# A change to a kernel

A Trainium2 kernel in Tile. Each change is traced through the code before it is run; then its result is given, and at the end why.

## The inputs

From the reference program:

~~~python
kernel_name = 'mk_conv_seq_d2_conv_nchw384_70bf76'
~~~

The reference program's inputs, by name, type and shape:

~~~text
x: float32 [8, 384, 32, 32]
L0_conv_w_qkv: float32 [1152, 384]
L0_conv_b_qkv: float32 [1152]
L0_conv_w_proj: float32 [384, 384]
L0_conv_b_proj: float32 [384]
L0_conv_g1: float32 [384]
L0_conv_beta1: float32 [384]
L0_conv_g2: float32 [384]
L0_conv_beta2: float32 [384]
L0_conv_w_fc1: float32 [1536, 384]
L0_conv_b_fc1: float32 [1536]
L0_conv_w_fc2: float32 [384, 1536]
L0_conv_b_fc2: float32 [384]
L1_conv_dw_w: float32 [384, 1, 7, 7]
L1_conv_dw_b: float32 [384]
L1_conv_ln_w: float32 [384]
L1_conv_ln_b: float32 [384]
L1_conv_w1: float32 [384, 1536]
L1_conv_b1: float32 [1536]
L1_conv_grn_gamma: float32 [1536]
L1_conv_grn_beta: float32 [1536]
L1_conv_w2: float32 [1536, 384]
L1_conv_b2: float32 [384]
~~~

## The kernel

This version passes the check below. Parts that the changes do not touch are left out, as marked.

~~~python
import heapq
from contextlib import ExitStack
import concourse.bass as bass
import concourse.tile as tile
from concourse import mybir
from concourse._compat import with_exitstack
from concourse.masks import make_identity
F32 = mybir.dt.float32
AF = mybir.ActivationFunctionType
ALU = mybir.AluOpType
AX = mybir.AxisListType
P = 128
B, C, H, W = 8, 384, 32, 32
N = H * W
CT = C // P
HEADS, HD = 8, 48
NP = HEADS // 2
HID = 4 * C
HT = HID // P
KS, PAD = 7, 3
HP, WP = H + 2 * PAD, W + 2 * PAD
NH = N // 2
# ... lines 23 to 75 left out
_WIDTHS = [
    ("bqk", 2 * CT), ("bv", NP), ("bproj", CT), ("g1", CT), ("beta1", CT), ("g2", CT), ("beta2", CT),
    ("bfc1", HT), ("bfc2", CT), ("dww", CT * KS * KS), ("dwb", CT), ("lnw", CT), ("lnb", CT),
    ("b1", HT), ("gamma", HT), ("gbeta", HT), ("b2", CT),
# ... lines 80 to 85 left out
class Flow:
    def __init__(self):
        self.now, self.n, self.due, self.inside = 0.0, 0, [], False
    def pe(self, us):
        self.now += us
        if self.inside:
            return
        self.inside = True
        while self.due and self.due[0][0] <= self.now:
            at, _, chain, paced = heapq.heappop(self.due)
            self._step(chain, at, paced)
        self.inside = False
    def _step(self, chain, at, paced):
        wait = next(chain, None)
# ... lines 100 to 111 left out
        for _ in chain:
# ... lines 113 to 130 left out
):
    nc = tc.nc
    PSUM = bass.MemoryType.PSUM
    const = ctx.enter_context(tc.tile_pool(name="const", bufs=1))
    one = ctx.enter_context(tc.tile_pool(name="one", bufs=1))
    two = ctx.enter_context(tc.tile_pool(name="two", bufs=2))
    three = ctx.enter_context(tc.tile_pool(name="three", bufs=3))
    ring = ctx.enter_context(tc.tile_pool(name="ring", bufs=9))
    small = ctx.enter_context(tc.tile_pool(name="small", bufs=4))
    dram = ctx.enter_context(tc.tile_pool(name="dram", bufs=4, space=bass.MemoryType.DRAM))
    ps_s = ctx.enter_context(tc.tile_pool(name="ps_s", bufs=2, space=PSUM))
    ps_o = ctx.enter_context(tc.tile_pool(name="ps_o", bufs=4, space=PSUM))
    flow = Flow()
# ... lines 144 to 149 left out
    def half(h):
        return slice(h * NH, (h + 1) * NH)
    def image_of(t, b):
        return t[b] if isinstance(b, int) else t[bass.ds(b, 1)].rearrange("o c n -> (o c) n")
    def load_x(b, tag, parts=2, engine=nc.sync):
        xt = one.tile([P, CT, N], F32, tag=tag, bufs=2 if tag == "xn" else 1, name=f"{tag}_{b}")
        src = image_of(x, b).rearrange("(c p) n -> p c n", p=P)
        for i in range(parts):
            cols = slice(i * N // parts, (i + 1) * N // parts)
            engine.dma_start(out=xt[:, :, cols], in_=src[:, :, cols])
        return xt
    vec = const.tile([P, NVEC], F32, name="vec")
    wv_sb = const.tile([P, CT, C], F32, name="wv_sb")
    wproj_sb = const.tile([P, CT, C], F32, name="wproj_sb")
    ones = const.tile([P, P], F32, name="ones")
    eps0 = const.tile([P, 1], F32, name="eps0")
# ... lines 166 to 168 left out
    attn = const.tile([P, NP, NH], F32, name="attn")
# ... lines 170 to 173 left out
    bv = const.tile([P, NP], F32, name="bv")
    bout = const.tile([P, CT], F32, name="bout")
    bfc1 = const.tile([P, HT], F32, name="bfc1_f")
    b1 = const.tile([P, HT], F32, name="b1_f")
    b2 = const.tile([P, CT], F32, name="b2_f")
    def col(name, i):
        at, width = VEC[name]
# ... lines 181 to 185 left out
        return ap.rearrange("p (h w) -> p h w", w=W)
    def o_tile(name):
        return ps_o.tile([P, NH], F32, tag="o", name=name)
    def s_tile(name):
        return ps_s.tile([P, N], F32, tag="s", name=name)
    def weighted(dst, part, name, k):
        if k == 0:
            nc.vector.tensor_scalar(dst, part, col(name, 0), None, ALU.mult)
        else:
            nc.vector.scalar_tensor_tensor(dst, part, col(name, k), dst, ALU.mult, ALU.add)
    def column_sums(ps, i, weights, rows=slice(0, P)):
        nc.tensor.matmul(out=ps[rows, i : i + 1], lhsT=weights, rhs=ones[:, 0:1], start=True, stop=True)
        flow.pe(0.2)
    def columns(name):
        at, width = VEC[name]
        return vec[:, at : at + width]
    class Weights:
        def __init__(self, plan, held=None):
            self.todo = list(plan)
            self.tiles = {}
            self.held, self.owed = held, 0
            for _ in range(9):
                self.load()
        def release(self):
            self.held = None
            owed, self.owed = self.owed, 0
# ... lines 212 to 233 left out
    def plan_fc2(tag):
        return [((f"fc2_{tag}", a), chunk(wfc2, c)) for c, a in enumerate(RAW)]
    def block_of(w, m, k):
        at = ((m - 1) * HT + 4 * (k - 1)) * P
        return w[:, at : at + 4 * P]
    def plan_thirds(name, w, sums):
        plan = []
        for i, form in enumerate(FORMS):
            plain = form[0] == "a"
            plan.append(((name, i), block_of(w, int(form[1]), int(form[2])) if plain else sums[:, i, :]))
# ... lines 244 to 246 left out
    def plan_singly(name, sums):
        return [((name, g, j), sums[:, g, 5 * j : 5 * j + 5, :]) for g in range(sums.shape[1]) for j in range(3)]
# ... lines 249 to 254 left out
    def plan_w2(tag, fast=True):
        if fast:
            return plan_thirds(f"w2_{tag}", w2, s_w2)
        return [((f"w2_{tag}", a), chunk(w2, c)) for c, a in enumerate(RAW)]
    def linear(lhsT, rhs, nk, name):
        ps = ps_s.tile([P, N], F32, tag="s", name=name)
# ... lines 261 to 271 left out
    def linear_half(lhsT, rhs, nk, h, name, bank=o_tile):
        ps = bank(name)[:, :NH]
# ... lines 274 to 294 left out
    def make_thirds(what, src, us, spare):
        steps, thirds[what] = thirds_of(src, spare)
        for step in steps:
            nc.vector.tensor_tensor(*step)
            yield us
    def tiles_by_thirds(weights, wname, g, rhs, c, banks, behind):
        for slot, n in enumerate(SINGLY):
# ... lines 302 to 329 left out
    def accumulate(bank, pairs):
        for k, (lhsT, rhs) in enumerate(pairs):
            nc.tensor.matmul(out=bank, lhsT=lhsT, rhs=rhs, start=k == 0, stop=k == len(pairs) - 1)
# ... lines 333 to 341 left out
    def token_sums(t, name, fold, wait):
        width = t.shape[-1]
        if fold is None:
            total = o_tile(name)[:, :width]
            nc.tensor.matmul(out=total, lhsT=ones, rhs=t, start=True, stop=True)
            flow.pe(U * width / NH)
            return [(total, slice(0, width))]
        rows = [slice(0, 64), slice(64, P)]
        parts = [(fold, slice(0, width))]
        if fold == "columns":
            parts = [(j, slice(j * width // 2, (j + 1) * width // 2)) for j in range(2)]
        for j, cols in parts:
            nc.gpsimd.dma_start(out=t[rows[j], cols], in_=t[rows[1 - j], cols], accum_op=ALU.add)
        yield wait
        totals = []
        for j, cols in parts:
            total = o_tile(f"{name}_{j}")[:, : cols.stop - cols.start]
            for i in rows:
                nc.tensor.matmul(out=total[i, :], lhsT=ones[rows[j], :64], rhs=t[rows[j], cols], start=True, stop=True)
            flow.pe(U * width / NH / 2)
            totals.append((total, cols))
        return totals
    def layernorm(src, dst, h, eps, g, name, switch, spare=None, spaced=False, slow=1.0, fold=None, wait=3.4, gentle=False, late=0, lag=0, fold_squares=True):
        cols = h if isinstance(h, slice) else half(h)
        if isinstance(h, slice):
            h = h.start
        width = cols.stop - cols.start
# ... lines 369 to 371 left out
        else:
            a = one.tile([P, NH], F32, tag="ln_a", name=f"{name}_a{h}")[:, :width]
        nc.vector.tensor_tensor(a, src[:, 0, cols], src[:, 1, cols], ALU.add)
        if gentle:
            yield 1.2
        nc.vector.tensor_tensor(a, a, src[:, 2, cols], ALU.add)
        yield 2.6 * slow
        totals = yield from token_sums(a, f"{name}_sum{h}", fold, wait)
        yield 0.8
        for ct in range(CT):
            for total, part in totals:
                to, of = dst[:, ct, cols][:, part], src[:, ct, cols][:, part]
                nc.vector.scalar_tensor_tensor(to, total, -1.0 / C, of, ALU.mult, ALU.add)
# ... lines 385 to 387 left out
        if not spare:
            squares = [three.tile([P, NH], F32, tag="ln_sq", name=f"{name}_sq{h}_{ct}")[:, :width] for ct in range(CT)]
        for ct in range(CT):
            nc.scalar.activation(squares[ct], dst[:, ct, cols], AF.Square)
# ... lines 392 to 402 left out
        totals = yield from token_sums(squares[0], f"{name}_var{h}", fold, wait)
        yield 0.8
        if not spare:
            rstd = one.tile([P, NH], F32, tag="ln_rstd", name=f"{name}_rstd{h}")[:, :width]
        if switch:
            ln_table()
        for var, part in totals:
            nc.scalar.activation(rstd[:, part], var, AF.Ln, bias=eps, scale=1.0 / C)
        nc.scalar.activation(rstd, rstd, AF.Exp, scale=-0.5)
        yield (2.6 if switch else 1.2) * slow + late
        for ct in range(CT):
# ... lines 414 to 451 left out
    def qk(b, xn, weights=None):
# ... lines 453 to 456 left out
        def finish(i, m, src, cols=slice(0, N)):
            at = i * CT + m
            bias = bqk[:, at : at + 1]
# ... lines 460 to 513 left out
        ps = o_tile(f"v_{b}_{t}")
# ... lines 515 to 526 left out
    def values(b, xn, tiles=range(KT)):
# ... lines 528 to 530 left out
        for ct in range(CT):
# ... lines 532 to 544 left out
    def average(b, qh, m, outs, sums, backs):
# ... lines 546 to 550 left out
        at = (qh * NP + m) * 8
        part = sums[:, at : at + 8]
        rows = attn[HD : HD + 65 : 64, m, :]
# ... lines 554 to 576 left out
    def attention(b, xt, qT, kT, last_tile, ready, first, next_image):
        sums = two.tile([P, 2 * NP * 8], F32, tag="sums", name=f"sums_{b}")
        outs, chains, ps, backs = {}, {}, {}, ({}, {})
# ... lines 580 to 616 left out
        for n in range(len(steps) + 2):
# ... lines 618 to 627 left out
            if n - 2 == len(steps) // 2 + 6:
# ... lines 629 to 638 left out
                ln = layernorm(xt, xn, 0, eps0, "g2", f"ln2_{b}", False, spaced=True, slow=slow, fold=fold, wait=4.5)
# ... lines 640 to 650 left out
    def exact_attention(xt, qT, kT):
# ... lines 652 to 654 left out
        for qt in range(N // P):
            for m in range(NP):
                for j in range(2):
                    q0 = qt * P
                    head = 2 * m + j
                    rows = slice(64 * j, 64 * j + HD)
# ... lines 661 to 695 left out
    def gelu_half(hid, m, h, xn, weights, wname, name, bank=o_tile):
        w = weights.at(wname, m // CM)[:, m % CM * CT : (m % CM + 1) * CT, :]
        ps = linear_half(lambda k: w[:, k, :], lambda k: xn[:, k, :], CT, h, f"{name}_{h}_{m}", bank)
# ... lines 699 to 705 left out
    def pad_half(xt, r, n):
        rows = slice(n * H // 2, (n + 1) * H // 2)
        nc.scalar.copy(inner(r)[:, rows, :], xt[:, r, half(n)].rearrange("p (h w) -> p h w", w=W))
    def first_to_pad(xt, r, n, bank):
        part, own = (image(t) for t in (bank, xt[:, r, half(n)]))
        rows = slice(n * H // 2, (n + 1) * H // 2)
        nc.vector.scalar_tensor_tensor(inner(r)[:, rows, :], part, col("bfc2", r), own, ALU.add, ALU.add)
    def pad_to_x(xt, r, n):
        rows = slice(n * H // 2, (n + 1) * H // 2)
        nc.scalar.copy(image(xt[:, r, half(n)]), inner(r)[:, rows, :])
        yield 0
    def mlp(b, xt, xn, weights, tag, ln, rest, before_fc2=None, behind_ln=None):
# ... lines 718 to 738 left out
        bias = lambda r: col("bfc2", r)
# ... lines 740 to 743 left out
    def by_thirds(xt, pair, e, made, weights, wname, column, done, name, direct=False, last=False):
# ... lines 745 to 750 left out
        def product(pairs, n=None):
# ... lines 752 to 763 left out
        def temporary(key):
            return two.tile([P, NH], F32, tag="r", name=f"{name}_{key}")
        def bias(r, dst, part):
# ... lines 767 to 875 left out
    def inside(dy, dx, y0, y1):
        rows = slice(max(y0, PAD - dy), min(y1, H + PAD - dy))
        return rows, slice(max(0, PAD - dx), min(W, W + PAD - dx))
    def size(dy, dx, y0, y1):
        rows, cols = inside(dy, dx, y0, y1)
        return 120 + (rows.stop - rows.start) * (cols.stop - cols.start)
    def convolution(acc, us, first=(), y0=0, y1=H, ready=tuple(range(CT)), taken=None, helped=0):
        done = [0] * CT
        ct, n = None, 0
# ... lines 885 to 887 left out
        while min(done) < taps:
# ... lines 889 to 896 left out
            rows, cols = inside(dy, dx, y0, y1)
# ... lines 898 to 907 left out
    def help_convolution(acc, us, taken):
        yield 8.0
        for ct in reversed(range(CT)):
            taken[ct] = float("inf")
            for i in TAPS[KS * KS - HELPED :]:
                dy, dx = divmod(i, KS)
                for h in range(2):
# ... lines 915 to 923 left out
                    nc.gpsimd.dma_start(out=acc[:, ct, half(h)], in_=t, accum_op=ALU.add)
                    yield us
# ... lines 926 to 928 left out
    def grn_up(b, weights, tag):
# ... lines 930 to 932 left out
        def gelu(g, r):
            m = g + 4 * (r - 1)
            other_table(y[:, m, :], y[:, m, :], AF.Gelu, bias=b1[:, m : m + 1])
        def square(g, r):
            m = g + 4 * (r - 1)
            nc.scalar.activation(waste, y[:, m, :], AF.Square, accum_out=gx[:, m : m + 1])
        for g in range(HT // CT):
            tiles = {}
            def bank(name):
                name = "x" if name in "jqm" else name
                if name not in tiles:
                    tiles[name] = o_tile(f"h_{b}_{g}_{name}")
                return tiles[name]
            def behind(n):
# ... lines 947 to 949 left out
                elif g and n == 1:
                    square(g - 1, 2)
                elif g and n == 4:
                    square(g - 1, 1)
                elif n == 14:
                    gelu(g, 3)
                elif n == 7:
                    square(g, 3)
# ... lines 958 to 960 left out
        for what in (gelu, square):
# ... lines 962 to 964 left out
    def grn_up_straight(b, acc, weights, tag):
        y = one.tile([P, HT * N], F32, tag="big", name=f"y_{b}").rearrange("p (m n) -> p m n", m=HT)
        gx = small.tile([P, HT], F32, tag="gx", name=f"gx_{b}")
        for i in range(HT // 2):
            raw = weights.at(f"w1_{tag}", i, "A")
            for m, tiles in ((i, (0, 1, 2)), (i + HT // 2, (5, 3, 4))):
                ps = linear(lambda k: raw[:, tiles[k], :], lambda k: acc[:, k, :], CT, f"h_{b}_{m}")
                other_table(y[:, m, :], ps, AF.Gelu, bias=b1[:, m : m + 1])
# ... lines 973 to 975 left out
    def grn_down_straight(b, y, kept, weights, tag, index, todo):
        rows = [r for r, _ in todo]
        res = []
        def load():
            if len(res) < len(todo):
                r, part = todo[len(res)]
                t = three.tile([P, NH], F32, tag="res", bufs=4, name=f"res_{b}_{r}_{part.start}")[:, : part.stop - part.start]
                nc.sync.dma_start(out=t, in_=kept[r * P : (r + 1) * P, part])
                res.append(t)
        for _ in range(3):
            load()
        for n, (r, part) in enumerate(todo):
            keys = RAW[2 * r : 2 * r + 2]
            tiles = [weights.at(f"w2_{tag}", key)[:, k, :] for key in keys for k in range(HT // 2)]
            ps = o_tile(f"o2_{b}_{r}")[:, : part.stop - part.start]
            for k in range(HT):
                nc.tensor.matmul(out=ps, lhsT=tiles[k], rhs=y(k, part), start=(k == 0), stop=(k == HT - 1))
                flow.pe(U * (part.stop - part.start) / NH)
                if k == 2 and rows.index(r) == n and r + 1 in rows:
                    for key in RAW[2 * r + 2 : 2 * r + 4]:
                        scaled(b, weights.at(f"w2_{tag}", key), key, True)
            if r not in rows[n + 1 :]:
# ... lines 998 to 1000 left out
            nc.sync.dma_start(out=image_of(out, index)[r * P : (r + 1) * P, part], in_=res[n])
            load()
    LAST = [slice(i * W, j * W) for i, j in ((0, 13), (13, 22), (22, 32))]
    CUTS = LAST[0].stop, LAST[0].stop + NH
    PIECES = (
        ((0, slice(0, CUTS[0])),),
        ((1, slice(0, LAST[1].stop - CUTS[0])),),
        ((1, slice(LAST[1].stop - CUTS[0], NH)), (0, slice(CUTS[0], NH))),
    )
    def places(y):
# ... lines 1011 to 1014 left out
        first = [t.rearrange("p (m n) -> p m n", n=NH) for t in first]
# ... lines 1016 to 1022 left out
    def last_up(acc, y, n, gx, weights):
        part, wa = LAST[n], f"w1_{B - 1}_{n}"
        for i in range(HT // 2):
            raw = weights.at(wa, i, "A")
            for m, tiles in ((i, (0, 1, 2)), (i + HT // 2, (5, 3, 4))):
                ps = o_tile(f"h_last_{n}_{m}")[:, : part.stop - part.start]
                for k in range(CT):
                    nc.tensor.matmul(
                        out=ps, lhsT=raw[:, tiles[k], :], rhs=acc[:, k, part], start=(k == 0), stop=(k == CT - 1)
                    )
                    flow.pe(U * (part.stop - part.start) / NH)
                at, pieces = 0, []
                for slot, (which, cols) in enumerate(PIECES[n], n):
                    width = cols.stop - cols.start
                    pieces.append((y(m // 2, which)[:, m % 2, cols], ps[:, at : at + width], slot))
                    at += width
                for dst, src, _ in pieces:
                    other_table(dst, src, AF.Gelu, bias=b1[:, m : m + 1])
# ... lines 1041 to 1043 left out
    def grn_scale(b, gx, weights, tag, y=None, wait=6.5):
        other_table(gx, gx, AF.Sqrt)
        yield wait
        ps = o_tile(f"gxsum_{b}")
        nc.tensor.matmul(out=ps[:, :HT], lhsT=ones, rhs=gx, start=True, stop=True)
# ... lines 1049 to 1051 left out
        nc.vector.tensor_scalar(mean, mean, 1.0 / HID, GRN_EPS, ALU.mult, ALU.add)
        nc.vector.reciprocal(mean, mean)
        scale = small.tile([P, HT], F32, tag="gscale", name=f"gscale_{b}")
        nc.vector.scalar_tensor_tensor(scale, gx, mean, columns("gamma"), ALU.mult, ALU.mult)
        nc.vector.tensor_scalar(scale, scale, 1.0, None, ALU.add)
        row_scale[b] = scale
# ... lines 1058 to 1061 left out
        if b == B - 1:
            for i, n in ((0, 1), (0, 0), (2, 0), (4, 0), (2, 1), (4, 1)):
                for m in range(2 * i, 2 * i + 4):
                    t = y(m // 2, n)[:, m % 2, :]
                    if (i, n) == (0, 0):
                        nc.vector.tensor_scalar(t, t, scale[:, m : m + 1], None, ALU.mult)
                    else:
                        nc.scalar.mul(t, t, scale[:, m : m + 1])
            return
        yield 1.5
        for m in range(HT):
            nc.scalar.mul(y[:, m, :], y[:, m, :], scale[:, m : m + 1])
            yield 1.1
    row_scale = {}
    def scaled(b, w, key, spare=False):
# ... lines 1077 to 1082 left out
        nc.vector.tensor_tensor(w, w, factors, ALU.mult)
        return w
    def grn_down_last(y, kept, weights):
# ... lines 1086 to 1088 left out
        for n, parts in enumerate(parts_last(src)):
            at = n * NH
            for part in parts:
                width = part.shape[-1]
                nc.sync.dma_start(out=xt[:, :, at : at + width], in_=part)
                at += width
        yield
        e = [three.tile([P, 2, NH], F32, tag="p", name=f"w2_e_{b}_{i}") for i in range(2)]
        def done(r, n):
            at = n * NH
            for part in parts_last(image_of(out, b)[r * P : (r + 1) * P, :])[n]:
                width = part.shape[-1]
                nc.sync.dma_start(out=part, in_=xt[:, r, at : at + width])
# ... lines 1102 to 1108 left out
    def grn_down(b, y, xt, weights, tag, index):
        e = [three.tile([P, 2, NH], F32, tag="p", name=f"w2_e_{b}_{i}") for i in range(2)]
# ... lines 1111 to 1116 left out
    def after(first, chain, us=0):
        if us:
            yield us
        while first is not None and first.gi_frame is not None:
            yield 1.0
        yield from chain
    def load_wv():
        nc.scalar.dma_start(out=wv_sb, in_=wv.rearrange("p (c o) -> p c o", c=CT))
    def folds(weights):
        t = two.tile([P, NH], F32, tag="r", name="wv_beta1")[:, :C]
        for k in range(CT):
            weighted(t, wv_sb[:, k, :], "beta1", k)
        u = attn.rearrange("p m n -> p (m n)")
        for m in range(HT):
            w = weights.at("fc1_0", m // CM)[:, m % CM * CT : (m % CM + 1) * CT, :]
            for k in range(CT):
                weighted(u[:, m * P : (m + 1) * P], w[:, k, :], "beta2", k)
            yield 1.0
        ps = o_tile("bv_f")
        for head in range(HEADS):
            j, m = head % 2, head // 2
            column_sums(ps, m, t[:, head * HD : (head + 1) * HD], slice(64 * j, 64 * j + HD))
        for j in range(2):
            rows = slice(64 * j, 64 * j + HD)
            nc.vector.tensor_tensor(bv[rows, :], ps[rows, :NP], columns("bv")[rows, :], ALU.add)
        for own, other in pieces(lambda m: bv[:, m : m + 1]):
            nc.sync.dma_start(out=other, in_=own)
        yield 3.0
        ps = o_tile("bfc1")
        for m in range(HT):
            column_sums(ps, m, u[:, m * P : (m + 1) * P])
        nc.vector.tensor_tensor(bfc1, ps[:, :HT], columns("bfc1"), ALU.add)
        ps = o_tile("bout")
        for ct in range(CT):
            for m in range(CT):
                nc.tensor.matmul(
                    out=ps[:, ct : ct + 1],
                    lhsT=wproj_sb[:, m, ct * P : (ct + 1) * P],
                    rhs=bv[:, m : m + 1],
                    start=(m == 0),
                    stop=(m == CT - 1),
                )
        nc.vector.tensor_tensor(bout, ps[:, :CT], columns("bproj"), ALU.add)
    def pause():
        for _ in range(24):
            if quiet:
                yield 1.0
    def sums_singly(w, store, spare):
        shape = store.shape
        t = spare[:, : shape[1] * shape[2] * P].rearrange("p (g n o) -> p g n o", n=shape[2], o=P)
        nc.gpsimd.dma_start(out=t, in_=w.rearrange("p (g n o) -> p g n o", n=shape[2], o=P))
        yield 9.0
        yield from pause()
        r = {n: t[:, :, i, :] for i, n in enumerate(SINGLY)}
        a12, a13, a21, a22, a23, a31, a32, a33 = (r[n] for n in (12, 13, 9, 4, 14, 0, 3, 10))
        def plus(dst, one_, other, op=ALU.add):
            nc.vector.tensor_tensor(dst, one_, other, op)
        def minus(dst, one_, other):
            nc.vector.scalar_tensor_tensor(dst, one_, -1.0, other, ALU.mult, ALU.subtract)
# ... lines 1176 to 1207 left out
        nc.vector.tensor_scalar(r[12], a12, -1.0, None, ALU.mult)
        nc.vector.tensor_scalar(r[14], r[14], -1.0, None, ALU.mult)
        yield 1.0
        nc.gpsimd.dma_start(out=store, in_=t)
    def prepare(weights, aside):
# ... lines 1213 to 1219 left out
        def load_blocks(w, name, *which):
            t = one.tile([P, CT, N], F32, tag="acc", name=name).rearrange("p c n -> p (c n)")
            parts = []
            for j, (m, k) in enumerate(which):
# ... lines 1224 to 1226 left out
        def spare(name):
            return three.tile([P, NH], F32, tag="res", bufs=4, name=name)
        def forms(name, w, store):
# ... lines 1230 to 1243 left out
            nc.vector.scalar_tensor_tensor(y, a11, -1.0, a33, ALU.mult, ALU.subtract)
# ... lines 1245 to 1252 left out
            nc.vector.tensor_scalar(a12, a12, -1.0, None, ALU.mult)
            keep_form(12, a12)
            nc.vector.tensor_scalar(a23, a23, -1.0, None, ALU.mult)
# ... lines 1256 to 1273 left out
            keep_form(1, a32)
        def shift_through_w1():
            for i in range(0, HT // 2, CT):
                t = one.tile([P, CT, N], F32, tag="xn", bufs=2, name=f"w1_lnb_{i}").rearrange("p c n -> p (c n)")
                t = t[:, : CT * 6 * P]
                nc.gpsimd.dma_start(out=t, in_=w1[:, i * 6 * P : (i + CT) * 6 * P])
                t = t.rearrange("p (i a o) -> p i a o", a=6, o=P)
                yield 22.0
                for r, order in enumerate(((0, 1, 2), (5, 3, 4))):
                    dst = t[:, :, order[0], :]
                    nc.vector.tensor_scalar(dst, dst, col("lnb", 0), None, ALU.mult)
                    for k in (1, 2):
                        nc.vector.scalar_tensor_tensor(dst, t[:, :, order[k], :], col("lnb", k), dst, ALU.mult, ALU.add)
                yield 5.0
                ps = ps_s.tile([P, N], F32, tag="s", name=f"b1_{i}")
                for r, a in enumerate((0, 5)):
                    for k in range(CT):
                        column_sums(ps, r * CT + k, t[:, k, a, :])
                for r in range(2):
                    for k in range(CT):
                        m = i + r * HT // 2 + k
                        bias = dict(bias=col("b1", m), scale=1.0)
                        nc.scalar.activation(b1[:, m : m + 1], ps[:, r * CT + k : r * CT + k + 1], AF.Identity, **bias)
        def shift_through_w2():
            for r in range(CT):
                t = blocks(f"w2_gbeta_{r}")
                for s in range(2):
                    nc.gpsimd.dma_start(out=t[:, s], in_=chunk(w2, 2 * r + s).rearrange("p (k o) -> p k o", o=P))
                yield 14.0
                h = HT // 2
                for s in range(2):
                    yield from pause()
                    g = columns("gbeta")[:, s * h : (s + 1) * h].unsqueeze(2).to_broadcast((P, h, P))
                    nc.vector.tensor_tensor(t[:, s], t[:, s], g, ALU.mult)
                    yield 1.0
                yield from pause()
# ... lines 1310 to 1315 left out
                ps = ps_s.tile([P, N], F32, tag="s", name=f"b2_{r}")
                column_sums(ps, 0, t[:, 0, 0, :])
                nc.scalar.activation(b2[:, r : r + 1], ps[:, :1], AF.Identity, bias=col("b2", r), scale=1.0)
# ... lines 1319 to 1331 left out
    def first_values(xn):
# ... lines 1333 to 1335 left out
        sums, values_of = {}, {}
        def cols(i):
            return slice(i * n, (i + 1) * n)
        def total(kind, i, k, parts):
            if (kind, i) not in sums:
                pool, tag = (ps_o, "o") if kind == "sum" else (ps_s, "s")
                sums[kind, i] = pool.tile([P, 2 * n], F32, tag=tag, name=f"ln1_0_{kind}{i}")
            for j in parts if k is None else [k]:
                rhs = xn[:, j, cols(i)] if kind == "sum" else held[i][:, j, :]
                nc.tensor.matmul(
                    out=sums[kind, i][:, :n], lhsT=ones, rhs=rhs, start=(j == parts[0]), stop=(j == parts[-1])
                )
        def step(what):
# ... lines 1349 to 1351 left out
            if op == "A":
                first, second = ((xn[:, 0, cols(i)], xn[:, 1, cols(i)]), (a, xn[:, 2, cols(i)]))[k]
# ... lines 1354 to 1356 left out
            elif op == "S":
                dst = xn[:, k, cols(i)]
                nc.vector.scalar_tensor_tensor(dst, sums["sum", i][:, :n], -1.0 / C, dst, ALU.mult, ALU.add)
            elif op == "Q":
                nc.scalar.activation(t[:, k, :], xn[:, k, cols(i)], AF.Square)
            elif op == "L":
                nc.scalar.activation(a, sums["var", i][:, :n], AF.Ln, bias=eps0, scale=1.0 / C)
            elif op == "E":
                nc.scalar.activation(a, a, AF.Exp, scale=-0.5)
            elif op == "M":
                dst = xn[:, k, cols(i)]
                nc.vector.scalar_tensor_tensor(dst, dst, col("g1", k), a, ALU.mult, ALU.mult)
# ... lines 1369 to 1372 left out
        for what in FIRST.split():
            if what.startswith("sum"):
                i = int(what[3])
                added = f"A{i}0" in FIRST
                if added:
                    sums["sum", i] = ps_o.tile([P, 2 * n], F32, tag="o", name=f"ln1_0_sum{i}")
                    nc.tensor.matmul(out=sums["sum", i][:, :n], lhsT=ones, rhs=held[i][:, 3, :], start=True, stop=True)
                else:
                    total("sum", i, None, (0, 1, 2))
            elif what.startswith("var"):
                i = int(what[3])
                total("var", i, int(what[4]) if what[4:] else None, (0, 1, 2) if what[4:] else (0,))
            else:
                step(what)
    def whether_fine():
# ... lines 1388 to 1390 left out
        nc.vector.tensor_tensor(fine[:, 0:1], fine[:, 0:1], fine[:, 1:2], ALU.mult)
        return fine
    def whether_again(fine):
        ps = o_tile("n_fine")
        nc.tensor.matmul(out=ps[:, :1], lhsT=ones, rhs=fine[:, 0:1], start=True, stop=True)
# ... lines 1396 to 1399 left out
    def main():
        nc.gpsimd.memset(ones, 1.0)
        nc.gpsimd.memset(eps0, EPS0)
# ... lines 1403 to 1409 left out
        nc.sync.dma_start(out=wproj_sb, in_=wproj.rearrange("p (c o) -> p c o", c=CT))
        ln_table()
        warm = o_tile("warm")
        for _ in range(9):
            nc.tensor.matmul(out=warm[:, :P], lhsT=ones, rhs=ones, start=True, stop=True)
        first_values(xn)
        nc.gpsimd.memset(bv, 0.0)
# ... lines 1417 to 1435 left out
        weights = Weights(plan, "fc2_0")
        t = three.tile([P, 2, NH], F32, tag="p", name="wqk_beta1").rearrange("p a n -> p (a n)")[:, : 2 * C]
        for k in range(CT):
            weighted(t, wqk_in(large[0])[:, k, :, :].rearrange("p m o -> p (m o)"), "beta1", k)
        ps = o_tile("bqk")
        for i in range(2 * CT):
            column_sums(ps, i, t[:, i * P : (i + 1) * P])
        nc.vector.tensor_tensor(bqk, ps[:, : 2 * CT], columns("bqk"), ALU.add)
        nc.vector.tensor_scalar(bqk[:, :CT], bqk[:, :CT], SCALE, None, ALU.mult)
        state = {"help": None, "xn": xn, "conv": None, "acc": None, "norm1": None, "norm3": None}
        kept = {}
        def start_conv(b, us, *first):
            acc = state["acc"] = one.tile([P, CT, N], F32, tag="acc", name=f"acc_{b}")
            taken = {}
            state["conv"] = flow.spawn(convolution(acc, us, first, taken=taken, helped=HELPED), paced=True)
            state["help"] = flow.spawn(help_convolution(acc, 2.7, taken), paced=True)
        def conv_norm(b, ln):
            if b == 0:
                xn = state["xn"]
                norm = abreast(xn, xn, eps0, "g1", "ln1_1", True, gentle=True, fold=False, slow=1.3)
# ... lines 1456 to 1472 left out
                yield from sums_singly(w[:, g * width : (g + 1) * width], store[:, g : g + 1], spare)
                yield 8.0
        def end_convolution(b):
            if b > 0:
                flow.finish(state["help"])
                flow.finish(state["conv"])
        def end_soon(b):
            end_convolution(b)
            yield 16.0 if b > 1 else 22.0
        def norm_of_next(b, us):
            xn, name = state["xn"], f"ln1_{b + 1}"
            places = [three.tile([P, NH], F32, tag="res", bufs=4, name=f"{name}_{i}") for i in range(4)]
            pairs = [(h, places[2 * h], places[2 * h + 1]) for h in range(2)]
            rows = [slice(0, 64), slice(64, P)]
            def fold(t, h):
                nc.gpsimd.dma_start(out=t[rows[h], :], in_=t[rows[1 - h], :], accum_op=ALU.add)
            def total(t, h, kind):
                if kind == "sum":
# ... lines 1491 to 1497 stand in the diff
                nc.vector.tensor_tensor(a, xn[:, 0, half(h)], xn[:, 1, half(h)], ALU.add)
            for h, a, _ in pairs:
                nc.vector.tensor_tensor(a, a, xn[:, 2, half(h)], ALU.add)
                fold(a, h)
            yield us
            sums = [total(a, h, "sum") for h, a, _ in pairs]
            yield 0.8
            for h, a, square in pairs:
                for ct in range(CT):
                    part = xn[:, ct, half(h)]
                    nc.vector.scalar_tensor_tensor(part, sums[h], -1.0 / C, part, ALU.mult, ALU.add)
                    if ct < 2:
                        nc.scalar.activation((square, a)[ct], part, AF.Square)
                yield 3.0
            for h, a, square in pairs:
                nc.vector.tensor_tensor(square, square, a, ALU.add)
                nc.scalar.activation(a, xn[:, 2, half(h)], AF.Square)
                yield 1.5
            for h, a, square in pairs:
                nc.vector.tensor_tensor(square, square, a, ALU.add)
                fold(square, h)
            yield 8.0
            sums = [total(square, h, "var") for h, _, square in pairs]
            yield 0.8
            ln_table()
            for h, a, _ in pairs:
                nc.scalar.activation(a, sums[h], AF.Ln, bias=eps0, scale=1.0 / C)
                nc.scalar.activation(a, a, AF.Exp, scale=-0.5)
            yield 50.0
            for h, a, _ in pairs:
                for ct in range(CT):
                    part = xn[:, ct, half(h)]
                    nc.vector.scalar_tensor_tensor(part, part, col("g1", ct), a, ALU.mult, ALU.mult)
                    yield 1.2
        def before_fc2(b):
            end_convolution(b)
            spare = state["spare"] = one.tile([P, CT, N], F32, tag="xn", bufs=2, name=f"thirds_{b}")
            if b > 0:
                state["w1"] = flow.spawn(after(state["norm3"], make_thirds("w1", state["acc"], 1.4, spare)))
        def next_values(b):
            if b < B:
                flow.finish(state["norm1"])
# ... lines 1540 to 1542 left out
        def last_norm(part, slow):
            return layernorm(last[0], last[0], part, eps1, "lnw", f"ln3_{B - 1}", True, slow=slow)
        ready = [], []
        def last_convolution(h, ct, ln=None):
# ... lines 1547 to 1552 left out
            if ct == 0:
                rows = (LAST[0].stop // W, H) if h else (0, LAST[0].stop // W)
                conv = convolution(last[0], 0.76 if h else 0.66, (), *rows, ready[h])
# ... lines 1556 to 1558 left out
        for b in range(B):
# ... lines 1560 to 1589 left out
            if b < B - 1:
# ... lines 1591 to 1593 left out
                scale = flow.spawn(grn_scale(b - 1, gx, weights, b - 1, y))
                next_values(b + 1)
                flow.finish(scale)
# ... lines 1597 to 1600 left out
            else:
# ... lines 1602 to 1604 left out
                scale = flow.spawn(grn_scale(b - 1, gx, weights, b - 1))
                flow.finish(state["norm_a"])
                sums = small.tile([P, CT + 1, HT], F32, tag="gx_last", bufs=1, name="gx_last")
                y_last = places(y)
                last_up(last[0], y_last, 0, sums, weights)
                flow.finish(scale)
                halves = lambda k, part: y[:, k, part]
# ... lines 1612 to 1616 left out
        last_up(last[0], y_last, 1, sums, weights)
# ... lines 1618 to 1620 left out
        gx = sums[:, 0, :]
        nc.vector.tensor_tensor(gx, gx, sums[:, 1, :], ALU.add)
        down = grn_down_last(y_last, kept[B - 1], weights)
        next(down)
        last_up(last[0], y_last, 2, sums, weights)
        for i in range(2, CT + 1):
            nc.vector.tensor_tensor(gx, gx, sums[:, i, :], ALU.add)
        scale = flow.spawn(grn_scale(B - 1, gx, weights, B - 1, y_last, 4.5))
        grn_down_straight(*args, f"{B - 2}_b", B - 2, blocks[-1:])
        flow.finish(scale)
# ... lines 1631 to 1636 left out
    def exact_path():
        exact[0] = True
        load_wv()
        with tc.For_i(0, B) as b:
# ... lines 1641 to 1644 left out
            flow.finish(both(xn, xn, eps0, "g1", "ln1_x", True))
# ... lines 1646 to 1650 left out
            flow.finish(layernorm(xt, xn, 0, eps0, "g2", "ln2_x", True))
            ln = layernorm(xt, xn, 1, eps0, "g2", "ln2_x", True)
# ... lines 1653 to 1665 left out
def _vectors(i):
# ... lines 1667 to 1670 left out
    def pairs(a):
# ... lines 1672 to 1676 left out
    parts = {
        "bqk": np.concatenate([tiles(bqkv[:C][DENSE]), tiles(bqkv[C : 2 * C][DENSE])], 1),
        "bv": pairs(bqkv[2 * C :]),
# ... lines 1680 to 1684 left out
        "bfc1": tiles(i["L0_conv_b_fc1"]),
# ... lines 1686 to 1690 left out
        "b1": tiles(i["L1_conv_b1"]),
# ... lines 1692 to 1696 left out
def _arrays(i):
    import numpy as np
    def rows(a):
        a = np.asarray(a)
        return a.reshape(-1, P, a.shape[1]).transpose(1, 0, 2).reshape(P, -1)
    def columns(a):
        a = np.asarray(a)
        return a.reshape(-1, P, a.shape[1] // P, P).transpose(1, 2, 0, 3).reshape(P, -1)
# ... lines 1705 to 1715 left out
    qk = np.concatenate([wqkv[:C][DENSE].T, wqkv[C : 2 * C][DENSE].T], 1)
    return {
        "x": np.asarray(i["x"]).reshape(B, C, N),
        "vecs": _vectors(i),
        "wqk": rows(qk),
        "wqkt": in_thirds(qk, [[CT - 1 - r, 2 * CT - 1 - r] for r in range(CT)]),
        "wv": rows(wqkv[2 * C :].T),
        "wproj": rows(np.asarray(i["L0_conv_w_proj"])[:, DENSE].T),
        "wfc1": columns(np.asarray(i["L0_conv_w_fc1"]).T),
        "wfc2": columns(np.asarray(i["L0_conv_w_fc2"]).T),
        "w1": in_pairs(i["L1_conv_w1"]),
        "w1t": in_thirds(i["L1_conv_w1"], [[4 * r + g for g in range(4)] for r in range(CT)]),
        "w2": columns(i["L1_conv_w2"]),
    }
def kernel(**inputs):
# ... lines 1731 to 1735 left out
    for name, a in _arrays(inputs).items():
        a = np.ascontiguousarray(a)
        arrays[f"in_{name}"] = a
        args.append(nc.dram_tensor(f"in_{name}", a.shape, mybir.dt.from_np(a.dtype), kind="ExternalInput").ap())
    args.append(nc.dram_tensor("out_y", (B, C, N), F32, kind="ExternalOutput").ap())
# ... lines 1741 to 1744 left out
~~~

## The check

Each version is built for the chip and then run in the instruction-level simulator with its race detector on. The run must end, and the outputs must be finite and agree with the reference within bounds. A version can fail by a data race, a semaphore race, a deadlock, NaN or inf, wrong values, a read of memory that it has not written, or a refusal by the build. The simulator fills memory that was never written with NaN and refuses most reads of bytes that still belong to an earlier tile. Tile gives a tile its slot at its first write; tiles of one tag take their slots in the order in which the code first writes them, while other ready work may be reordered; a deadlock over slots is found when the kernel is built.

## Change 1, to the kernel above

~~~diff
--- before.py
+++ after.py
@@ -1491,7 +1491,10 @@
                     ps = s_tile(f"{name}_sum{h}")[:, :NH]
                 else:
                     ps = o_tile(f"{name}_var{h}")
-                nc.tensor.matmul(out=ps, lhsT=ones[rows[h], :], rhs=t[rows[h], :], start=True, stop=True)
+                for j in range(2):
+                    r = slice(64 * h + 32 * j, 64 * h + 32 * j + 32)
+                    c = slice(256 * j, 256 * j + 256)
+                    nc.tensor.matmul(out=ps[:, c], lhsT=ones[r, :], rhs=t[r, c], start=True, stop=True)
                 flow.pe(U / 2)
                 return ps
             for h, a, _ in pairs:
~~~

### Trace

1. The diff has one hunk, in `total` inside `norm_of_next`. It replaces one matmul, 64 rows deep and 512 columns wide, with two matmuls for j = 0, 1. Each takes rows `64 * h + 32 * j` to +32 of `ones` and `t`, and writes columns `256 * j` to +256 of the same `ps`. `ps` is `s_tile(...)[:, :NH]` for "sum" and `o_tile(...)` for "var". No tag, tile count or semaphore changes, and `flow.pe(U / 2)` stays.

2. Slices run by hand: h=0, j=0 gives rows 0..32 and columns 0..256. h=0, j=1 gives rows 32..64 and columns 256..512. h=1 gives rows 64..96 and 96..128 with the same two column ranges. Operands are `ones[r, :]` of [32,128], `t[r, c]` of [32,256] and an output of [128,256]. NH is 512, so the last column index fits.

3. Is an operand illegal? The contraction depth is 32 on both sides, and the start partitions are 0, 32, 64 and 96, which the Trainium skill's TensorE page lists as the row tile positions. The output starts at partition 0 and holds 1 KiB per partition, within a 2 KiB bank. Nothing here supports a refusal.

4. Are the bytes read written beforehand? `a` is written over all 128 partitions and 512 columns by the two `tensor_tensor` adds. `fold(a, h)` then accumulates rows `rows[1 - h]` onto `rows[h]`. For h=0, rows 0..64 hold the folded values, and both new reads fall inside them. `square` has the same shape. `nc.gpsimd.memset(ones, 1.0)` covers every row of `ones`. Tile orders the reads after the fold DMA, so no unwritten read arises.

5. Does `start=True` on the second matmul destroy the first result? Both write one bank: "sum" uses bytes 0..2048 of the s tile, "var" the whole o tile. The start flag clears the written bits of the bank, not its data, and no later matmul accumulates there. Columns 0..256 keep their values, so this suspicion ends without harm.

6. Are the two matmuls of one h ordered in PSUM? Row tile 0 (rows 0..32) and row tile 32 (rows 32..64) occupy different row groups of the array. Matmuls on different row groups run concurrently, about 4 ns apart by the skill's row tiling section. Both write all four quadrants of one bank. The skill's PSUM page states that different row tiles may not access one bank at the same time, that software must synchronize them, and that such writes in one bank × quadrant raise PSUM_COLLISION; disjoint columns do not help.

7. Does Tile add a wait between them? Both instructions are TensorE, and Tile gives two TensorE instructions on one bank queue order only. That is explicitly insufficient across row tiles; the Tile page's advice is to give each row tile its own PSUM tile. Here `ps` is created once per call, and nothing but the loop header stands between the two matmuls. `flow.pe` comes after both. Issue order does not separate the writes in time, so this is a PSUM bank conflict, repeated for h=0 and h=1, "sum" and "var".

8. How did the old code differ? One matmul per `ps` meant one row tile per bank. h=0 and h=1 used row tiles 0 and 64, but each `total` call allocates its own tile, hence separate banks. In `token_sums`, the two matmuls into one `total` read the same `rows[j]` and write different partitions `i`: the same row tile with different column tiles, which may share a bank.

9. Are the values right in any case? After the fold, a token's channel sum needs all 64 rows of `rows[h]`. Columns 0..256 now sum only rows 0..32 of them, and columns 256..512 only rows 32..64. Half the contributions are dropped from each mean and variance. Squares stay nonnegative and eps is added under `Ln`, so the result is finite but wrong: a second fault, visible only when outputs are compared.

10. Weighing: the lines that call `norm_of_next` are left out, but its name `ln1_{b + 1}` and its use of `state["xn"]` suggest it runs for later images. The bank conflict arises as soon as its first "sum" pair executes, with the race detector on; the wrong statistics surface only at the final comparison. The forecast is a PSUM bank conflict first, with wrong values as the fault that would remain behind it.

Verdict before the run: it fails with a data race (chance of passing: 3 in 100).

### Result

The version failed with a data race.

~~~text
PsumBankConflict: PSUM bank conflict (core 0): PE WRITE(ln1_2_sum0_3488) and the earlier PE WRITE(ln1_2_sum0_3488) both use PSUM bank 0, partitions 0-31, and nothing orders them: the earlier instruction is PE instruction #1465 and engine PE is only synchronized with PE instructions through #1453. PSUM collision: two Tensor Engine matmuls from different row tiles (stationary operands at SBUF partitions 0 and 32, tiling mode 32x128) write the same PSUM bank quadrant (partitions 0-127 and 0-127) without ordering. The PE array runs different row tiles of one tiling mode concurrently; on trn2 this is NRT error 1004 (PSUM_COLLISION) at 4 or more fp32 columns per matmul and silently wrong sums at 1-2 columns.
Prior Instruction I-3489 :  PE Matmult wait:S[DVE_49]>=575 out=[dt.float32@ln1_2_sum0_3488_set:[[1024, 128], [1, 256]]] in=[dt.float32@ln1_2_0_3383_set:[[512, 32], [1, 256]], dt.float32@ones_88_set:[[128, 32], [1, 128]]] start_tensor_calc=True stop_tensor_calc=True tile_size=(32, 128) tile_position=(0, 0) 
Current Instruction I-3490 :  PE Matmult out=[dt.float32@ln1_2_sum0_3488_set+256:[[1024, 128], [1, 256]]] in=[dt.float32@ln1_2_0_3383_set+16640:[[512, 32], [1, 256]], dt.float32@ones_88_set+4096:[[128, 32], [1, 128]]] start_tensor_calc=True stop_tensor_calc=True tile_size=(32, 128) tile_position=(32, 0)  update:S[PE_49]+=4
~~~

## Why change 1 failed

Another version passed the same check. Against the failing version (the hunks that bear on the fault; 5 others are left out):

~~~diff
--- before.py
+++ after.py
@@ -1483,32 +1492,41 @@
             xn, name = state["xn"], f"ln1_{b + 1}"
             places = [three.tile([P, NH], F32, tag="res", bufs=4, name=f"{name}_{i}") for i in range(4)]
             pairs = [(h, places[2 * h], places[2 * h + 1]) for h in range(2)]
-            rows = [slice(0, 64), slice(64, P)]
+            quarters = [slice(j * NH // 2, (j + 1) * NH // 2) for j in range(2)]
             def fold(t, h):
-                nc.gpsimd.dma_start(out=t[rows[h], :], in_=t[rows[1 - h], :], accum_op=ALU.add)
-            def total(t, h, kind):
-                if kind == "sum":
-                    ps = s_tile(f"{name}_sum{h}")[:, :NH]
-                else:
-                    ps = o_tile(f"{name}_var{h}")
-                for j in range(2):
-                    r = slice(64 * h + 32 * j, 64 * h + 32 * j + 32)
-                    c = slice(256 * j, 256 * j + 256)
-                    nc.tensor.matmul(out=ps[:, c], lhsT=ones[r, :], rhs=t[r, c], start=True, stop=True)
+                nc.gpsimd.dma_start(out=t[ROWS[h], :], in_=t[ROWS[1 - h], :], accum_op=ALU.add)
+            def strip(h, j):
+                return slice(64 * h + 32 * j, 64 * h + 32 * j + 32)
+            def fold_again(t, h):
+                for j, q in enumerate(quarters):
+                    nc.gpsimd.dma_start(out=t[strip(h, j), q], in_=t[strip(h, 1 - j), q], accum_op=ALU.add)
+            def totals(kind, of):
+                both_banks = s_tile(f"{name}_{kind}0").rearrange("p (j n) -> p j n", j=2)[:, :, : NH // 2]
+                single = [o_tile(f"{name}_{kind}1_{j}")[:, : NH // 2] for j in range(2)]
+                for h in range(2):
+                    for j, q in enumerate(quarters):
+                        out = single[j] if h else both_banks[:, j, :]
+                        rows = strip(h, j)
+                        nc.tensor.matmul(out=out, lhsT=ones[rows, :], rhs=of[h][rows, q], start=True, stop=True)
                 flow.pe(U / 2)
-                return ps
+                whole = lambda t: t.rearrange("p (j n) -> p j n", j=2)
+                return [[(both_banks, whole)], [(single[j], lambda t, q=q: t[:, q]) for j, q in enumerate(quarters)]]
             for h, a, _ in pairs:
                 nc.vector.tensor_tensor(a, xn[:, 0, half(h)], xn[:, 1, half(h)], ALU.add)
             for h, a, _ in pairs:
                 nc.vector.tensor_tensor(a, a, xn[:, 2, half(h)], ALU.add)
                 fold(a, h)
-            yield us
-            sums = [total(a, h, "sum") for h, a, _ in pairs]
+            yield 8.0
+            for h, a, _ in pairs:
+                fold_again(a, h)
+            yield us - 8.0
+            sums = totals("sum", [a for _, a, _ in pairs])
             yield 0.8
             for h, a, square in pairs:
                 for ct in range(CT):
                     part = xn[:, ct, half(h)]
-                    nc.vector.scalar_tensor_tensor(part, sums[h], -1.0 / C, part, ALU.mult, ALU.add)
+                    for ps, view in sums[h]:
+                        nc.vector.scalar_tensor_tensor(view(part), ps, -1.0 / C, view(part), ALU.mult, ALU.add)
                     if ct < 2:
                         nc.scalar.activation((square, a)[ct], part, AF.Square)
                 yield 3.0
~~~

The added loop issues two matmuls into one `ps`: j=0 reads `ones` and `t` at partitions 0 to 31 and writes columns 0 to 255, j=1 reads partitions 32 to 63 and writes columns 256 to 511. Those start partitions are two row tiles, printed as `tile_position=(0, 0)` and `(32, 0)` with `tile_size=(32, 128)`. Both outputs lie in the same 2 KiB of `ln1_2_sum0`, bank 0, all quadrants. I-3490 carries no wait; PE is synchronized with itself only through #1453, while I-3489 is #1465. The deciding rule, in the message and in the Trainium skill's PSUM page, is that different row tiles of one tiling mode may not write one bank quadrant at the same time; disjoint columns do not help, and queue order is not enough.

`totals` cures it: `both_banks` views the 4 KiB s tile as two halves and takes the first 256 columns of each, so j=0 and j=1 write different banks, and `single` gives h=1 two o tiles. The four row tiles thus have four banks. A chip would be harmed: the skill measured error 1004 at 4 or more fp32 columns, and here each matmul writes 256.

The trace in hindsight. Steps 6 and 7 decided it: two row tiles, one bank, queue order only. The numbers of steps 2 and 5 recount correctly, and the flag suspicion in step 5 rightly closes, since nothing accumulates afterwards. Step 10 rested the call for later images on left-out lines; the message's `ln1_2_sum0` settles that `norm_of_next` runs with b = 1.

Step 9's second fault, each 256-column half summing 32 of 64 folded rows, was not run to a comparison. The passing version does not have it: in the printed sum lines, `fold_again` adds strip `1 - j` onto strip `j` for that quarter before `totals` reads it; the matching lines for the squares are left out.

To carry over. When a matmul is split along its contraction rows at 32-partition starts, check that each row tile writes its own PSUM bank, since disjoint columns and PE queue order do not separate them, and that the dropped rows were folded in beforehand.
